# A change to a kernel

A Trainium2 kernel in raw Bass. Each change is traced through the code before it is run; then its result is given, and at the end why.

## The inputs

From the reference program:

~~~python
kernel_name = 'mk_adj_resnorm_d4_adj_r2_9172c1'
~~~

The reference program's inputs, by name, type and shape:

~~~text
x: float32 [4096, 128]
adj: float32 [4096, 4096]
L0_gnn_kernel: float32 [128, 128]
L0_gnn_bias: float32 [128]
L0_gnn_beta: float32 [4096]
L1_gnn_W1: float32 [128, 20]
L1_gnn_b1: float32 [20]
L1_gnn_W2: float32 [20, 20]
L1_gnn_b2: float32 [20]
L1_gnn_W3: float32 [20, 128]
L1_gnn_b3: float32 [128]
L2_gnn_W: float32 [128, 128]
L2_gnn_b: float32 [128]
L3_gnn_W_l: float32 [128, 128]
L3_gnn_W_r: float32 [128, 128]
L3_gnn_W_h: float32 [128, 128]
L3_gnn_W_g: float32 [128, 128]
L3_gnn_gamma: float32 [1]
~~~

## The kernel

This version passes the check below. Parts that the changes do not touch are left out, as marked.

~~~python
from contextlib import ExitStack
import numpy as np
from collections import namedtuple
import concourse.bass as bass
from concourse import mybir
F32 = mybir.dt.float32
F32R = mybir.dt.float32r
ALU = mybir.AluOpType
ACT = mybir.ActivationFunctionType
AX_X = mybir.AxisListType.X
P = 128
N = 4096
D = 128
H = 20
HA = H + 1
NB = N // P
CB = 4
CW = CB * P
NC = NB // CB
GB = 2
NG = NB // GB
TW = GB * CW
NSWEEP = 6
NARROW = (1, 2, 3)
FLAT = (0, 1, 2, 3)
S4, S5 = 4, 5
RAW = 8
HL = 4
XP = 4
EPS = 1e-5
SQRT_GUARD = 1e-8
GQ = N // CW
KP = NB // 2
PW = 2 * CW
NT = GQ * KP
SUB_AT = 18
# ... lines 37 to 43 stand in the diff
    "h1": (1, 2), "dinv0": (0,), "deg": (0,), "inv": (0,), "dg2": (0,), "t1": (0, 3, 4),
    "resid": (0, 3), "b3": (3,), "lb": (3,), "bst": (0, 3, 4), "agg": (0, 3, 4), "var": (0, 3, 4), "std": (0, 3, 4),
    "rc": (0, 3, 4), "rstd": (0, 3, 4), "norm": (0, 3, 4), "xt": (0, 3), "ht": (5,), "uw": (0, 1, 2),
    "vw": (3,), "xfin": (5,), "mm1": range(6), "rr": (0,), "mm2": (1, 2), "tx": (0, 3), "mu": (0, 3),
}
def summed(s):
    return "t1" if s == 4 else "resid"
def done(stage, s, r):
    return r + (1 + NC * sum(q < s for q in STAGES[stage]))
ORDER = (tuple(range(NC)), tuple(reversed(range(NC))), tuple(range(NC)), tuple(reversed(range(NC))))
AHEAD = (1, 2, 2)
LATE = (0, 1, 2, 3)
FILL = {4: (4, 5), 5: (5,)}
KEPT = tuple((c, c + 1) if c + 1 < NC else (c, c - 1) for c in range(NC))
# ... lines 58 to 60 left out
def joined(s, c, d):
    return s < len(AHEAD) and used(s, c, d) and ORDER[s].index(c) - ORDER[s].index(d) >= AHEAD[s]
# ... lines 63 to 66 left out
def order_of(s, c):
# ... lines 68 to 70 left out
    if s == 0:
# ... lines 72 to 76 left out
        last = [c - 1]
    else:
        last = [d for d in (c + 1, c - 1, c) if d in mine and d in KEPT[c]]
        if s == 1:
            mine.reverse()
    mine = [d for d in mine if d not in last] + last
# ... lines 83 to 120 left out
def sums_through(c, n):
    return sum(len(PLAIN[q]) - 1 for q in range(c)) + max(PLAIN[c].index(n), 1)
def split_no_0(c, n):
    return SPLIT_LIST.index((c, n))
STORES = [(s, r) for s in FLAT for r in range(NC) if any(i.fused for i in ITEMS[s, r])]
def row_end(s, r):
    return [(q, t) for q, t in sorted(ITEMS) if q == 0 or ITEMS[q, t][-1].kept].index((s, r)) + 1
def stored(s, c):
    return STORES.index((s, ORDER[s].index(c))) + 1 if (s, ORDER[s].index(c)) in STORES else 0
def same_bank(s, r):
    return max((n + 1 for n, (q, t) in enumerate(STORES) if (q, t) < (s, r) and t % 2 == r % 2), default=0)
def build(nc, adj_s, x_dram, beta_in, ident_in, comb_in, w, out):
    with ExitStack() as ctx:
        def sb(name, shape, dt=F32, on=ctx):
            return on.enter_context(nc.sbuf_tensor(name, shape, dt))
# ... lines 136 to 143 left out
        w3 = sb("w3", [P, D])
        w_l2 = sb("w_l2", [P, D])
        w_q, w_k, w_h, w_g = (sb(n, [P, D]) for n in ("w_q", "w_k", "w_h", "w_g"))
        bias0 = sb("bias0", [P, D])
        bias3, bias_l2 = sb("bias3", [P, D]), sb("bias_l2", [P, D])
        b1, b2 = sb("b1", [H, 1]), sb("b2", [H, 1])
        gamma = sb("gamma", [P, 1])
        beta = sb("beta", [P, NB])
        dinv = sb("dinv", [P, NB])
        sq, deg, inv, dg2 = (sb(n, [P, CB]) for n in ("sq", "deg", "inv", "dg2"))
        stats = sb("stats", [P, CB, 6])
        mv = sb("mv", [P, CB, 2])
        ve, std, rstd, nmr = (sb(n, [P, CB]) for n in ("ve", "std", "rstd", "nmr"))
# ... lines 157 to 165 stand in the diff
        o_s = sb("o_s", [P, CW])
        o_s_rest = sb("o_s_rest", [P, NB * HA - CW])
        with ExitStack() as narrow:
            kept_x = sb("kept_x", [P, 4, TW], F32, narrow)
        with ExitStack() as early:
            t0_hi = sb("t0_hi", [P, HL, TW], F32R, early)
        xf = sb("xf", [P, NB * D])
        with ExitStack() as swp:
            with ExitStack() as narrow:
                kept_s = sb("kept_s", [P, 4, TW], F32, narrow)
            st_hi = sb("st_hi", [P, NB * D], F32R, swp)
            with ExitStack() as narrow:
                kept_l = sb("kept_l", [P, 4, TW], F32, narrow)
            st_lo = sb("st_lo", [P, NB * D], F32R, swp)
            raw = sb("raw", [P, RAW, TW], F32, swp)
            with ExitStack() as narrow:
# ... lines 182 to 184 left out
            with ExitStack() as narrow:
                kept_e = sb("kept_e", [P, 4, TW], F32, narrow)
            with ExitStack() as early:
                x_hi = sb("x_hi", [P, NB * D], F32R, early)
            st5_hi = sb("st5_hi", [P, NB * D], F32R, swp)
            with ExitStack() as early:
                x_lo = sb("x_lo", [P, NB * D], F32R, early)
            with ExitStack() as narrow:
                kept_late = sb("kept_late", [P, 4, TW], F32, narrow)
            st5_lo = sb("st5_lo", [P, NB * D], F32R, swp)
            sums = sb("sums", [P, NC, CW], F32, swp)
            at = sb("at", [P, CW], F32, swp)
            xb = sb("xb", [P, CW], F32, swp)
            xt = sb("xt", [P, CW], F32, swp)
            xs = sb("xs", [P, CW], F32, swp)
            bx = sb("bx", [P, CW], F32, swp)
            rsum = sb("rsum", [P, TW], F32, swp)
# ... lines 202 to 210 stand in the diff
                ring = sb("ring", [P, RING, PW], F32, plain)
            ring_lo = sb("ring_lo", [P, RING, PW], F32R, att)
            bt = sb("bt", [P, CW], F32, att)
            q_hi = sb("q_hi", [P, 2, CW], F32R, att)
            q_lo = sb("q_lo", [P, 2, CW], F32R, att)
            k0_hi = sb("k0_hi", [P, CW], F32R, att)
            k0_lo = sb("k0_lo", [P, CW], F32R, att)
            m4, lrec, lg = (sb(n, [P, CB], F32, att) for n in ("m4", "lrec", "lg"))
            stats_a = sb("stats_a", [P, CB, 6], F32, att)
            ve_a, std_a, rstd_a, nmr_a = (sb(n, [P, NB], F32, att) for n in ("ve_a", "std_a", "rstd_a", "nmr_a"))
        h_b = rsum[:, 0:NB * H]
        row_folded = sums[:, 0, :]
        row_picker = comb[:, H:HA]
        w_t = bx
        w_qk, w_hg = k0, w_l2
        acc01 = ctx.enter_context(nc.psum_tensor("acc01", [P, PW], F32))
        acc = [acc01[:, 0:CW], acc01[:, CW:PW]]
        rs01 = ctx.enter_context(nc.psum_tensor("rs01", [P, PW], F32))
        e0, e1 = bank("e0"), bank("e1")
        e23 = ctx.enter_context(nc.psum_tensor("e23", [P, PW], F32))
        e2, e3 = e23[:, 0:CW], e23[:, CW:PW]
        ahead = [rs01[:, 0:CW], rs01[:, CW:PW]]
# ... lines 233 to 237 left out
        const_in, memset_done, out_done = sem("const_in"), sem("memset_done"), sem("out_done")
# ... lines 239 to 249 left out
        (wt_mm, wt_done, wt_mean, wt_scaled, wt_centred, qk_mm, qk_done, q_mm, q_hi_done,
         q_lo_done, k_hi_done, k_lo_done, v1_done, vh_done, vl_done, s_mm, s_copied, s_maxed,
         folded, mt_mm, m4_done, diag_done, row_mm, subbed, exped, ph_done, pl_done, pv_mm,
         bt_done, out_mm, lrec_done, lg_done, o1_done, o2_done, sa_done, mva_done, fin_ve,
         fin_std, fin_rc, fin_nmr, fin_x, fin_xa, l_mm) = (sem(n) for n in (
            "wt_mm wt_done wt_mean wt_scaled wt_centred qk_mm qk_done q_mm q_hi_done "
            "q_lo_done k_hi_done k_lo_done v1_done vh_done vl_done s_mm s_copied s_maxed "
            "folded mt_mm m4_done diag_done row_mm subbed exped ph_done pl_done pv_mm "
            "bt_done out_mm lrec_done lg_done o1_done o2_done sa_done mva_done fin_ve "
            "fin_std fin_rc fin_nmr fin_x fin_xa l_mm").split())
        def cols(t, c, width=CW):
            return t[:, c * width:(c + 1) * width] if isinstance(c, int) else t[:, bass.ds(c * width, width)]
# ... lines 262 to 298 left out
        def wait_slot(sp, s, c, g):
            if s == S4 and first(c) and g < RAW:
                sp.wait_ge(pe_tile, ring_through(T_WIDE - RAW + g))
            else:
                sp.wait_ge(lo_done, lo_no(s, c, g) - (RAW - 1))
        def wait_ring(sp, seq):
# ... lines 305 to 307 left out
            for c in range(NC):
                for n, i in enumerate(ITEMS[0, c]):
                    if i.seq == t:
                        if i.fused:
                            sp.wait_ge(pe_tile, JOINT_AT[c, n])
                            return
                        if (c, n) in SPLIT_LIST:
                            sp.wait_ge(lo_done, split_no_0(c, n) + 1)
                        else:
                            sp.wait_ge(pe_tile, SPLIT_AT[c, n])
                        sp.wait_ge(sum_done, sums_through(c, n))
                        return
            sp.wait_ge(pe_tile, ring_through(t))
# ... lines 321 to 325 left out
        def kept_tile(c, d, h):
            n = 2 * KEPT[c].index(d) + h
# ... lines 328 to 337 left out
                eng.wait_ge(res_in, 64 * (c - len(LATE) + 1))
            elif s == 1 and c in LATE:
                eng.wait_ge(late_in[c], 64)
        def group(t, g):
            return t[:, g * GB * D:(g + 1) * GB * D]
        def block_of(t, b):
            return t[:, b * D:(b + 1) * D]
        def ticks(tick):
            for t in range(NT + LAG):
                tick(t)
        def slot(n):
            return ring[:, n % RING, :]
        def key_block(b):
# ... lines 351 to 360 stand in the diff
        TURNED = {r: [q for q in range(NC) if (q + 1 if q > 3 else q + 2) == r] for r in range(NC)}
        S4_PREPARED = {0: 2, 1: 1, 14: 0}
        LN_PARTS = ((0, NB - CB), (NB - CB, NB))
        ACT_FIRST, DVE_FIRST, ACT_SECOND = (0, 6), (6, 20), (20, NB - CB)
        DVE_LAST, ACT_LAST = (NB - CB, NB - 2), (NB - 2, NB)
        RESULT = (ACT_FIRST + ("fin_xa", 1), DVE_FIRST + ("fin_x", 1), ACT_SECOND + ("fin_xa", 2),
                  DVE_LAST + ("fin_x", 2), ACT_LAST + ("fin_xa", 3))
        def score_bank(t):
            return (rs01, e23, acc01)[t % 3] if t < KP - 1 else (e23, rs01)[t % 2]
        def same_bank_earlier(t):
            if t < 3:
                return None
            return t - 3 if t <= KP else t - 2
# ... lines 374 to 388 left out
        def h_blocks(s, c):
            if s == 2:
                return blocks(cols(h_b, c, CB * H))
            return blocks(cols(h_a, c, CB * HA))[:, :, 0:H]
        def alone(eng):
            eng.sem_inc(past_wait, 1)
        def wait_h(eng, s, d):
            eng.wait_ge(S["uw"], done("uw", s, ORDER[s].index(d)))
        block = ctx.enter_context(nc.Block())
        @block.sync
        def _(sp):
# ... lines 400 to 403 left out
            def load_kept(c):
                if c > len(LATE):
                    sp.wait_ge(res_in, 64 * (c - len(LATE)))
                for d in KEPT[c]:
                    for h in range(2):
                        sp.dma_start(kept_tile(c, d, h), tile(c, 2 * d + h)).then_inc(res_in, 16)
            def load_late():
                sp.wait_ge(pe_acc, NC)
                for c in reversed(LATE):
                    for d in KEPT[c]:
                        for h in range(2):
                            sp.dma_start(kept_tile(c, d, h), tile(c, 2 * d + h)).then_inc(late_in[c], 16)
            def flat(s, r):
# ... lines 417 to 419 left out
                for n, i in enumerate(ITEMS[s, r]):
                    g = 2 * i.d + i.h
                    if s == 0 and c == 0 and n % (NG // XP) == 0:
                        part_no = g * XP // NG
                        sp.dma_start(cols(x, part_no, NB * D // XP),
                                     cols(x_dram, part_no, NB * D // XP)).then_inc(x_in[part_no], 16)
                    if i.kept:
                        continue
                    if i.seq == first_of_1 + RAW:
                        load_late()
                    wait_ring(sp, i.seq)
                    sp.dma_start(raw[:, i.seq % RAW, :], tile(c, g)).then_inc(raw_in[i.seq % RAW], 16)
            first_of_1 = min(i.seq for r in range(NC) for i in ITEMS[1, r] if not i.kept)
            def step(s, c, par):
                if s in FLAT:
                    flat(s, c)
                    return
                for g in range(NG):
                    wait_slot(sp, s, c, g)
                    k = slot_no(s, c, g)
                    sp.dma_start(raw[:, k, :], tile(c, group_no(s, c, g))).then_inc(raw_in[k], 16)
# ... lines 441 to 447 stand in the diff
            pool.wait_ge(first_in, 16 * len(consts_first))
            pool.wait_ge(x_in[0], 16)
            def keep_old_x(s, c):
                if s == 5:
                    if first(c):
                        pool.wait_ge(S[summed(4)], done(summed(4), 4, NC - 1))
                    else:
                        pool.wait_ge(S["xfin"], done("xfin", 5, c) - 1)
                        pool.wait_ge(S["mm1"], done("mm1", 5, c) - 1)
                    pool.wait_ge(S["norm"], done("norm", 4, NC - 1))
                else:
                    if not (s == 0 and first(c)):
# ... lines 460 to 465 left out
                if s == 0:
                    nc.gpsimd.tensor_tensor(blocks(xb[:, :]), blocks(cols(x, c)), over_blocks(bias0[:, :]),
                                            ALU.add).then_inc(S["xb"], 1)
                else:
                    nc.gpsimd.tensor_copy(xb[:, :], cols(x, row(s, c))).then_inc(S["xb"], 1)
            def first_row(c):
                for n in range(NG):
# ... lines 473 to 477 left out
                    if n == 5:
# ... lines 479 to 481 left out
                        nc.gpsimd.tensor_tensor(blocks(bx[:, :]), blocks(cols(x, c)), spread(cols(beta, c, CB)),
                                                ALU.mult).then_inc(S["bx"], 1)
            def step(s, c, par):
                if s == 0:
                    first_row(c)
                    return
                ps, pc = before(s, c)
                if ps in STAGES["xb"]:
                    keep_old_x(ps, pc)
            chunks(pool, step)
            keep_old_x(5, NC - 1)
            def add_one(j):
                part = cols(x, j, 2 * CW)
# ... lines 495 to 511 stand in the diff
            def stationary_hi(d):
                act.wait_ge(S["vw"], done("vw", 3, ORDER[3].index(d)))
                nc.scalar.activation(cols(st_hi, d), cols(v, d), ACT.Copy).then_inc(st_hi_done, 1)
            def stationary5_hi(d):
                act.wait_ge(S["norm"], done("norm", 4, d))
                nc.scalar.activation(cols(st5_hi, d), cols(x, d), ACT.Copy).then_inc(st5_hi_done, 1)
            def evacuate(s, c, par):
                if s in NARROW:
                    return
                if s == 0:
                    act.wait_ge(pe_acc, c + 1)
                else:
# ... lines 524 to 526 left out
                nc.scalar.activation(at[:, :], acc[par][:, :], ACT.Copy).then_inc(S["at"], 1)
            def store_ahead(s, r):
# ... lines 529 to 533 left out
                nc.scalar.activation(sums[:, row(s, r), :], ahead[r % 2], ACT.Copy).then_inc(sums_done, 1)
            def second(s, c):
# ... lines 536 to 542 left out
                elif s == 5:
                    act.wait_ge(S["mm1"], done("mm1", s, c))
                    nc.scalar.activation(cols(v, c), e2[:, :], ACT.Copy).then_inc(S["ht"], 1)
# ... lines 546 to 549 left out
            def normalise(s, c):
                if s in STAGES["norm"]:
                    act.wait_ge(S["rstd"], done("rstd", s, c))
                    here = cols(x, row(s, c))
                    for b in range(CB):
                        i = nc.scalar.activation(block_of(here, b), block_of(xs, b), ACT.Identity,
                                                 bias=nmr[:, b:b + 1], scale=rstd[:, b:b + 1])
                    i.then_inc(S["norm"], 1)
            def transposed(s, c):
                if s in STAGES["xt"]:
# ... lines 560 to 562 left out
                    nc.scalar.activation(xt[:, :], e2[:, :], ACT.Copy).then_inc(S["xt"], 1)
            def next_h(s, c):
                if s in STAGES["uw"]:
# ... lines 566 to 569 left out
                    nc.scalar.activation(h_blocks(s + 1, row(s, c)), blocks(e3[:, 0:CB * H]),
                                         ACT.Copy).then_inc(S["uw"], 1)
            def operand_hi(part):
                act.wait_ge(x_in[part], 16)
                nc.scalar.activation(cols(x_hi, part, NB * D // XP), cols(x, part, NB * D // XP),
                                     ACT.Copy).then_inc(x_hi_done, 1)
            def first_row(c):
                for n, i in enumerate(ITEMS[0, c]):
                    if c == 0 and n % (NG // XP) == 0:
                        operand_hi(n * XP // NG)
                    if n in SPLIT_0[c]:
# ... lines 581 to 584 left out
                        nc.scalar.activation(t0_hi[:, u % HL, :], tile_of(0, c, i), ACT.Copy).then_inc(hi_done, 1)
# ... lines 586 to 627 left out
            def step(s, c, par):
# ... lines 629 to 635 left out
                for g in range(NG):
# ... lines 637 to 646 left out
                    nc.scalar.activation(t_hi[:, g % HL, :], raw[:, k, :], ACT.Copy).then_inc(hi_done, 1)
# ... lines 648 to 659 left out
                if s == 5 and first(c):
                    act.wait_ge(wt_mm, 1)
                    nc.scalar.activation(w_t[:, 0:3 * D], e1[:, 0:3 * D], ACT.Copy).then_inc(wt_done, 1)
                if s == 5 and isinstance(c, int) and c == 1:
                    act.wait_ge(qk_mm, 1)
                    nc.scalar.activation(w_qk[:, :], e1[:, 0:D], ACT.Copy)
                    nc.scalar.activation(w_hg[:, :], e1[:, D:2 * D], ACT.Copy).then_inc(qk_done, 1)
                    nc.scalar.activation(k0_hi[:, :], cols(v, 0), ACT.Copy).then_inc(k_hi_done, 1)
                    query_hi(0)
            def keys_hi(c):
                act.wait_ge(S["ht"], done("ht", 5, c))
                nc.scalar.activation(cols(k_hi, c - 1), cols(v, c), ACT.Copy).then_inc(k_hi_done, 1)
            def query_hi(i):
                act.wait_ge(q_mm, i + 1)
                nc.scalar.activation(q_hi[:, i % 2, :], query_bank(i)[:, :], ACT.Copy).then_inc(q_hi_done, 1)
            for dst, src in consts_first:
                nc.scalar.dma_start(dst[:, :], src).then_inc(first_in, 16)
            chunks(act, step)
            evacuate(5, NC - 1, 1)
            def values_hi(j):
                k = SPLIT[j]
                act.wait_ge(v1_done, 2 * k * D // (2 * CW) + 1)
                nc.scalar.activation(v_hi[:, j, :], x[:, 2 * k * D:2 * (k + 1) * D], ACT.Copy).then_inc(vh_done, 1)
# ... lines 683 to 694 stand in the diff
                    act.wait_ge(pv_mm, t - RING + 1)
                nc.scalar.activation(slot(t), score_bank(t)[:, :], ACT.Copy).then_inc(s_copied, 1)
            def evacuate_weighted(i):
                act.wait_ge(pv_mm, (i + 1) * KP)
                if i > 0:
                    act.wait_ge(out_mm, i)
                nc.scalar.activation(bt[:, :], acc[i % 2][:, :], ACT.Copy).then_inc(bt_done, 1)
            def last_deviation(part):
                a, b = LN_PARTS[part]
                act.wait_ge(fin_ve, part + 1)
                nc.scalar.activation(std_a[:, a:b], ve_a[:, a:b], ACT.Sqrt).then_inc(fin_std, 1)
# ... lines 706 to 712 stand in the diff
                i, after = ends(t)
                if 0 <= t - EXP_AT < NT:
                    exponent(t - EXP_AT)
                if t < NT:
                    copy_scores(t)
                if t == 0:
                    second(5, NC - 1)
                if t == 2:
                    keys_hi(NC - 1)
                if i is not None and after == 1:
                    evacuate_weighted(i)
                if t < NT - KP and t % KP == KP - 6:
                    query_hi(t // KP + 1)
                if 11 <= t < 11 + NSPLIT:
# ... lines 727 to 730 left out
            evacuate_weighted(GQ - 1)
# ... lines 732 to 735 left out
        def _(dve):
# ... lines 737 to 759 left out
            def operand_lo(part):
                dve.wait_ge(x_hi_done, part + 1)
                nc.vector.tensor_tensor(cols(x_lo, part, NB * D // XP), cols(x, part, NB * D // XP),
                                        cols(x_hi, part, NB * D // XP).bitcast(F32), ALU.subtract).then_inc(x_lo_done, 1)
            def remainder(c, n):
                u = split_no_0(c, n)
                dve.wait_ge(hi_done, u + 1)
                nc.vector.tensor_tensor(t_lo[:, u % HL, :], tile_of(0, c, ITEMS[0, c][n]),
                                        t0_hi[:, u % HL, :].bitcast(F32), ALU.subtract).then_inc(lo_done, 1)
            def first_row(c):
                for n in range(NG):
# ... lines 771 to 774 left out
                    if n in PLAIN[c][1:]:
                        row_sum(c, PLAIN[c].index(n))
# ... lines 777 to 787 left out
            def stationary_lo(d):
                dve.wait_ge(st_hi_done, ORDER[3].index(d) + 1)
                nc.vector.tensor_tensor(cols(st_lo, d), cols(v, d), cols(st_hi, d).bitcast(F32),
                                        ALU.subtract).then_inc(st_lo_done, 1)
            def stationary5_lo(d):
                dve.wait_ge(st5_hi_done, d + 1)
                nc.vector.tensor_tensor(cols(st5_lo, d), cols(x, d), cols(st5_hi, d).bitcast(F32),
                                        ALU.subtract).then_inc(st5_lo_done, 1)
# ... lines 796 to 809 left out
            def degrees(s, c):
# ... lines 811 to 813 left out
                nc.vector.tensor_tensor(deg[:, :], e1[:, 0:CB], cols(beta, c, CB), ALU.add).then_inc(S["deg"], 1)
# ... lines 815 to 818 left out
                nc.vector.reciprocal(cols(dinv, c, CB), dg2[:, :]).then_inc(S["dinv0"], 1)
            def residual_1(s, c):
                if s in STAGES["t1"]:
# ... lines 822 to 836 left out
                    else:
                        dve.wait_ge(S["xb"], done("xb", s, c))
                        scale = cols(dinv, c, CB)
                        for b in range(CB):
                            i = nc.vector.scalar_tensor_tensor(
                                out=block_of(xs, b), in0=block_of(e0, b), scalar=scale[:, b:b + 1],
                                in1=block_of(xb, b), op0=ALU.mult, op1=ALU.add)
                        i.then_inc(S["t1"], 1)
            def residual_2(s, c):
# ... lines 846 to 853 left out
                elif s == 5:
                    dve.wait_ge(S["mm1"], done("mm1", s, c))
                    dve.wait_ge(S["xb"], done("xb", s, c))
                    nc.vector.tensor_tensor(cols(xf, c), e0[:, :], xb[:, :], ALU.add).then_inc(S["xfin"], 1)
            def statistics(s, c):
                if s in STAGES["bst"]:
                    dve.wait_ge(S[summed(s)], done(summed(s), s, c))
                    for b in range(CB):
                        i = nc.vector.bn_stats(stats[:, b, :], block_of(xs, b))
# ... lines 863 to 877 left out
            def laplacian_h(r):
                dve.wait_ge(S["mu"], done("mu", 3, r))
                c = row(3, r)
                here = blocks(cols(v, c))
                nc.vector.tensor_tensor(here, blocks(e3[:, :]), over_blocks(bias_l2[:, :]), ALU.add).then_inc(S["lb"], 1)
                dve.wait_ge(S["lb"], done("lb", 3, r))
                nc.vector.tensor_tensor(here, here, spread(cols(dinv, c, CB)), ALU.mult).then_inc(S["vw"], 1)
# ... lines 885 to 907 left out
            def step(s, c, par):
# ... lines 909 to 916 left out
                for g in range(NG):
# ... lines 918 to 923 left out
                    nc.vector.tensor_tensor(t_lo[:, k, :], raw[:, slot_no(s, c, g), :],
                                            t_hi[:, k, :].bitcast(F32), ALU.subtract).then_inc(lo_done, 1)
# ... lines 926 to 943 left out
                if s == 5 and isinstance(c, int) and c == 1:
                    dve.wait_ge(k_hi_done, 1)
                    nc.vector.tensor_tensor(k0_lo[:, :], cols(v, 0), k0_hi[:, :].bitcast(F32),
                                            ALU.subtract).then_inc(k_lo_done, 1)
                    query_lo(0)
            def keys_lo(c):
                dve.wait_ge(k_hi_done, c + 1)
                nc.vector.tensor_tensor(cols(k_lo, c - 1), cols(v, c), cols(k_hi, c - 1).bitcast(F32),
                                        ALU.subtract).then_inc(k_lo_done, 1)
            def centre_weights():
                dve.wait_ge(wt_done, 1)
                nc.vector.reduce_sum(w_mean[:, :], w_t[:, 2 * D:3 * D], AX_X).then_inc(wt_mean, 1)
                dve.wait_ge(wt_mean, 1)
                nc.vector.tensor_scalar(w_mean[:, :], w_mean[:, :], 1.0 / D, None, ALU.mult).then_inc(wt_scaled, 1)
                dve.wait_ge(wt_scaled, 1)
                nc.vector.tensor_tensor(w_t[:, 2 * D:3 * D], w_t[:, 2 * D:3 * D],
                                        w_mean[:, 0:1].broadcast_to([P, D]), ALU.subtract).then_inc(wt_centred, 1)
            def query_lo(i):
                dve.wait_ge(q_hi_done, i + 1)
# ... lines 963 to 973 stand in the diff
                if k == 0:
                    dve.wait_ge(folded, i)
                    nc.vector.tensor_copy(peak[:, :], score_bank(t)[:, :]).then_inc(s_maxed, 1)
                else:
                    dve.wait_ge(s_maxed, t)
                    nc.vector.tensor_tensor(peak[:, :], score_bank(t)[:, :], peak[:, :], ALU.max).then_inc(s_maxed, 1)
                if k == KP - 1:
                    dve.wait_ge(s_maxed, t + 1)
                    if i > 0:
                        dve.wait_ge(mt_mm, i)
                    nc.vector.tensor_tensor(folded_peak[:, :], peak[:, 0:CW], peak[:, CW:PW],
                                            ALU.max).then_inc(folded, 1)
# ... lines 986 to 990 left out
            def subtract(n):
                i, k = divmod(n, KP)
# ... lines 993 to 995 left out
                part = blocks(slot(n), 2)
                nc.vector.tensor_tensor(part, part, row, ALU.subtract).then_inc(subbed, 1)
# ... lines 998 to 1002 left out
            def finish_add(i):
# ... lines 1004 to 1008 left out
                nc.vector.tensor_tensor(cols(xf, i), o_s[:, :], cols(xf, i), ALU.add).then_inc(o2_done, 1)
            def finish_stats(i):
                dve.wait_ge(o2_done, i + 1)
                for b in range(CB):
                    n = nc.vector.bn_stats(stats_a[:, b, :], block_of(xf, i * CB + b))
# ... lines 1014 to 1018 left out
                n.then_inc(mva_done, 1)
            mva = mv_all[:, :].rearrange("p (b t) -> p b t", t=2)
            def last_variance(part):
                a, b = LN_PARTS[part]
                dve.wait_ge(mva_done, b // CB)
                nc.vector.tensor_scalar(ve_a[:, a:b], mva[:, a:b, 1], EPS, None, ALU.add).then_inc(fin_ve, 1)
            def last_scales(part):
                a, b = LN_PARTS[part]
                dve.wait_ge(fin_std, part + 1)
                nc.vector.reciprocal(rstd_a[:, a:b], std_a[:, a:b]).then_inc(fin_rc, 1)
                dve.wait_ge(fin_rc, part + 1)
                nc.vector.scalar_tensor_tensor(out=nmr_a[:, a:b], in0=mva[:, a:b, 0], scalar=-1.0,
                                               in1=rstd_a[:, a:b], op0=ALU.mult, op1=ALU.mult).then_inc(fin_nmr, 1)
# ... lines 1032 to 1056 stand in the diff
                if i is not None and after == 3 + later:
                    finish_add(i)
                if i is not None and after == 4 + later:
                    finish_stats(i)
            ticks(tick)
            last_variance(0)
            last_scales(0)
            last_norm(*DVE_FIRST)
            finish_sums(GQ - 1)
            finish_add(GQ - 1)
            finish_stats(GQ - 1)
            last_variance(1)
            last_scales(1)
            last_norm(*DVE_LAST)
        @block.tensor
        def _(pe):
            pe.wait_ge(memset_done, 4)
            mm = nc.tensor.matmul
            def epilogue_1(s, c, par):
                pe.wait_ge(S["at"], done("at", s, c))
                if s == 0:
# ... lines 1078 to 1080 left out
                    for b in range(CB):
                        mm(e0[:, b * D:(b + 1) * D], block_of(at, b), k0[:, :], start=True, stop=True)
                    if stored(0, c):
                        pe.wait_ge(sums_done, stored(0, c))
                    for b in range(CB):
                        i = mm(e1[:, b:b + 1], block_of(row_folded, b), ones_f[:, 0:1], start=True,
                               stop=not stored(0, c))
                        if stored(0, c):
                            i = mm(e1[:, b:b + 1], block_of(sums[:, c, :], b), row_picker, start=False, stop=True)
                elif s in (1, 2):
                    i = mm(e2[:, :], comb[:, :], at[:, :], start=True, stop=True)
                elif s == 3:
                    for b in range(CB):
                        i = mm(block_of(e0, b), block_of(at, b), w3[:, :], start=True, stop=True)
                else:
# ... lines 1096 to 1101 left out
                    for b in range(CB):
                        i = mm(e0[:, b * D:(b + 1) * D], block_of(at, b), ident[:, :], is_transpose=True,
                               start=True, stop=True)
                    if s == 5:
# ... lines 1106 to 1108 left out
                        for b in range(CB):
                            i = mm(e2[:, b * D:(b + 1) * D], block_of(xb, b), ident[:, :], is_transpose=True,
                                   start=True, stop=True)
                i.then_inc(S["mm1"], 1)
            def epilogue_2(s, c):
                if s in (1, 2):
                    pe.wait_ge(S["h1"], done("h1", s, c))
                    pe.wait_ge(S["uw"], done("uw", s, c) - 1)
                    for b in range(CB):
                        i = mm(e3[:, b * H:(b + 1) * H], xt[0:H, b * P:(b + 1) * P],
                               w2[:, :] if s == 1 else ident[0:H, 0:H], start=True, stop=True)
                    i.then_inc(S["mm2"], 1)
            def epilogue_3(s, c):
                if s in (0, 3):
                    pe.wait_ge(S["norm"], done("norm", s, c))
                    here = cols(x, row(s, c))
                    for b in range(CB):
                        i = mm(e2[:, b * D:(b + 1) * D], block_of(here, b), ident[:, :], is_transpose=True,
                               start=True, stop=True)
                    i.then_inc(S["tx"], 1)
            def epilogue_4(s, c):
                if s in (0, 3):
# ... lines 1131 to 1139 left out
                    for b in range(CB):
                        i = mm(e3[:, b * wide:(b + 1) * wide], block_of(xt, b), rhs[:, :], start=True, stop=True)
                    i.then_inc(S["mu"], 1)
            def turn_weights():
                for n, t in enumerate((w_q, w_k, w_h)):
                    i = mm(block_of(e1, n), t[:, :], ident[:, :], is_transpose=True, start=True, stop=True)
                i.then_inc(wt_mm, 1)
            def fold_weights():
                pe.wait_ge(wt_centred, 1)
                mm(block_of(e1, 0), block_of(w_t, 0), block_of(w_t, 1), start=True, stop=True)
                mm(block_of(e1, 1), block_of(w_t, 2), w_g[:, :], start=True, stop=True).then_inc(qk_mm, 1)
            def query(i):
# ... lines 1152 to 1158 left out
                mm(query_bank(i)[:, :], w_qk[:, :], cols(v, i), start=True, stop=True).then_inc(q_mm, 1)
            def first_sweep(c, par):
# ... lines 1161 to 1165 left out
                for n, i in enumerate(items):
# ... lines 1167 to 1169 left out
                    if n in SPLIT_0[c]:
# ... lines 1171 to 1175 left out
                        for b, m in blocks_of:
                            mm(a[:, :], block_of(x_hi, b), hi[:, m], start=(n == 0 and m.start == 0), stop=False)
                            mm(a[:, :], block_of(x_lo, b), hi[:, m], start=False, stop=False)
                        pe.wait_ge(lo_done, u + 1)
                        for b, m in blocks_of:
                            k = mm(a[:, :], block_of(x_hi, b), lo[:, m], start=False, stop=False)
                    else:
                        wait_tile(pe, 0, c, i)
                        for b, m in blocks_of:
                            k = mm(a[:, :], block_of(x, b), tile_of(0, c, i)[:, m],
                                   start=(n == 0 and m.start == 0), stop=False)
                    k.then_inc(pe_tile, 1)
                    if i.fused and i.h == 1:
# ... lines 1189 to 1191 left out
                        for b in range(CB):
                            t = tile_of(0, c, items[n - 1 + b // GB])
                            k = mm(f[32 * b:32 * b + HA, :], cols(h_a, i.d * CB + b, HA),
# ... lines 1195 to 1207 left out
                for n in range(CB):
                    m = mm(block_of(a, n), block_of(bx, n), ident[:, :], start=False, stop=(n == CB - 1))
                m.then_inc(pe_acc, 1)
            def fill(n):
# ... lines 1212 to 1217 left out
                for d in FILL[c]:
                    wait_h(pe, 0, d)
                    for b in range(CB):
                        t = kept_tile(c, d, b // GB)
                        m = mm(o[32 * b:32 * b + H, :], h_block(1, d * CB + b),
# ... lines 1223 to 1251 left out
            def products(s, r, n):
# ... lines 1253 to 1263 left out
                for j in range(GB):
                    b, k = i.d * CB + i.h * GB + j, 32 * (2 * i.h + j)
                    m = mm(a[k:k + H, :], h_block(s, b), t[:, j * CW:(j + 1) * CW],
                           start=(i.d == items[0].d), stop=(i.d == items[-1].d))
                if i.fused:
                    for j in range(GB):
                        b, k = i.d * CB + i.h * GB + j, 32 * (2 * (1 - i.h) + j)
                        m = mm(f[k:k + H, :], h_block(s + 1, b), t[:, j * CW:(j + 1) * CW],
# ... lines 1272 to 1306 left out
            def wide_sweep(s, c, par):
# ... lines 1308 to 1312 left out
                for g in range(NG):
                    k, gg = g % HL, group_no(s, c, g)
                    hi, lo = t_hi[:, k, :], t_lo[:, k, :]
                    if first(c) and g % 2 == 0:
                        if s == S4:
                            pe.wait_ge(st_lo_done, ORDER[3].index(gg // 2) + 1)
# ... lines 1319 to 1321 left out
                    for j in range(GB):
                        b, m = gg * GB + j, slice(j * CW, (j + 1) * CW)
                        mm(a[:, :], block_of(st_h, b), hi[:, m], start=(g == 0 and j == 0), stop=False)
                        mm(a[:, :], block_of(st_l, b), hi[:, m], start=False, stop=False)
                    pe.wait_ge(lo_done, lo_no(s, c, g) + 1)
                    for j in range(GB):
                        b, m = gg * GB + j, slice(j * CW, (j + 1) * CW)
                        i = mm(a[:, :], block_of(st_h, b), lo[:, m], start=False,
# ... lines 1330 to 1345 left out
            def scores(t):
                i, k = divmod(t, KP)
# ... lines 1348 to 1359 left out
                for u in range(2):
                    o = score_bank(t)[:, u * CW:(u + 1) * CW]
                    kh, kl = key_block(2 * k + u)
                    mm(o, kh, qh, start=True, stop=False)
                    mm(o, kh, ql, start=False, stop=False)
                    n = mm(o, kl, qh, start=False, stop=True)
                n.then_inc(s_mm, 1)
            def transpose_peak(i):
                pe.wait_ge(folded, i + 1)
                for b in range(CB):
                    n = mm(block_of(free_banks[i % 2], b), block_of(folded_peak, b), ident[:, :],
                           is_transpose=True, start=True, stop=True)
                n.then_inc(mt_mm, 1)
            def peak_row(i):
                pe.wait_ge(m4_done, i + 1)
                for b in range(CB):
                    n = mm(block_of(free_banks[i % 2], b), m4[:, b:b + 1].broadcast_to([P, P]), ident[:, :],
                           is_transpose=True, start=True, stop=True)
                n.then_inc(row_mm, 1)
            def weighted(n):
                i, k = divmod(n, KP)
                pe.wait_ge(exped, n + 1)
                if i == 0 and k % 4 == 0:
                    pe.wait_ge(v1_done, k // 4 + 1)
# ... lines 1384 to 1398 stand in the diff
                               start=False, stop=(k == KP - 1 and u == 1))
                    r.then_inc(pv_mm, 1)
                    return
                for u in range(2):
                    b = 2 * k + u
                    r = mm(o, block_of(x, b), slot(n)[:, u * CW:(u + 1) * CW], start=(b == 0), stop=(b == NB - 1))
                r.then_inc(pv_mm, 1)
            def out_proj(i):
                pe.wait_ge(bt_done, i + 1)
                for b in range(CB):
                    n = mm(acc[i % 2][:, b:b + 1], block_of(bt, b), ones_d[:, 0:1], start=True, stop=True)
                n.then_inc(l_mm, 1)
                for b in range(CB):
                    n = mm(block_of(free_banks[i % 2], b), block_of(bt, b), w_hg[:, :], start=True, stop=True)
                n.then_inc(out_mm, 1)
            def tick(t):
                i, after = ends(t)
                if t < NT:
# ... lines 1417 to 1428 stand in the diff
                    query(t // KP + 1)
            ticks(tick)
            out_proj(GQ - 1)
INPUTS = ["beta", "L0_gnn_kernel", "L0_gnn_bias", "L1_gnn_W1", "L1_gnn_b1", "L1_gnn_W2", "L1_gnn_b2", "L1_gnn_b3",
          "L2_gnn_W", "L2_gnn_b", "L3_gnn_W_l", "L3_gnn_W_r", "L3_gnn_W_h", "L3_gnn_W_g",
          "L3_gnn_gamma"]
def kernel(**inputs):
    import concourse.bacc as bacc
    from concourse.bass_utils import run_bass_kernel_spmd
    nc = bacc.Bacc("TRN2", target_bir_lowering=False, num_devices=1, dynamic_dma_scratch_size=4096)
    adj = np.asarray(inputs["adj"]).reshape(P, NC, CB, P, NG, GB).transpose(1, 4, 3, 5, 2, 0)
    arrays = {
        "adj_s": np.ascontiguousarray(adj).reshape(NC * NG, P, TW),
        "x": np.ascontiguousarray(inputs["x"]).reshape(P, NB * D),
        "beta": np.ascontiguousarray(inputs["L0_gnn_beta"]).reshape(P, NB),
# ... lines 1444 to 1453 left out
    out = nc.dram_tensor("out", (P, NB * D), F32, kind="ExternalOutput").ap()
# ... lines 1455 to 1457 left out
~~~

## The check

Each version is built for the chip and then run in the instruction-level simulator with its race detector on. The run must end, and the outputs must be finite and agree with the reference within bounds. A version can fail by a data race, a semaphore race, a deadlock, NaN or inf, wrong values, a read of memory that it has not written, or a refusal by the build. The simulator fills memory that was never written with NaN and refuses most reads of bytes that still belong to an earlier tile.

## Change 1, to the kernel above

~~~diff
--- before.py
+++ after.py
@@ -37,7 +37,10 @@
 EXP_AT = 19
 LAG = 21
 RING = 22
-SPLIT = tuple(range(1, KP, 2))
+SPLIT = tuple(k for k in range(KP) if k % 4)
+HALF = tuple(range(1, KP, 2))
+SPLIT_PAIRS = [n for n in range(NT) if n % KP in (SPLIT if n // KP < GQ - 2 else HALF)]
+NPH = 3
 NSPLIT = len(SPLIT)
 STAGES = {
     "xb": (0, 3, 4, 5), "bx": (0,), "at": range(6), "sq": (0,),
@@ -157,9 +160,13 @@
         mv_all = sb("mv_all", [P, NB * 2])
         w_mean = sb("w_mean", [P, 1])
         ones_d = sb("ones_d", [P, 1])
+        with ExitStack() as last:
+            x_lo_v = sb("x_lo_v", [P, NB * D], F32R, last)
         x = sb("x", [P, NB * D])
         with ExitStack() as narrow:
             kept_v = sb("kept_v", [P, 4, TW], F32, narrow)
+        with ExitStack() as last:
+            v_lo_more = sb("v_lo_more", [P, KP // 4, 2 * D], F32R, last)
         v = sb("v", [P, NB * D])
         with ExitStack() as narrow:
             h_a = sb("h_a", [P, NB * HA], F32, narrow)
@@ -202,9 +209,8 @@
         with ExitStack() as att:
             k_hi = sb("k_hi", [P, N - CW], F32R, att)
             k_lo = sb("k_lo", [P, N - CW], F32R, att)
-            p_hi = sb("p_hi", [P, 2, PW], F32R, att)
+            p_hi = sb("p_hi", [P, NPH, PW], F32R, att)
             v_hi = sb("v_hi", [P, NSPLIT, 2 * D], F32R, att)
-            v_lo = sb("v_lo", [P, NSPLIT, 2 * D], F32R, att)
             peak = sb("peak", [P, PW], F32, att)
             folded_peak = sb("folded_peak", [P, CW], F32, att)
             with ExitStack() as plain:
@@ -351,10 +357,10 @@
             if b < CB:
                 return block_of(k0_hi, b), block_of(k0_lo, b)
             return block_of(k_hi, b - CB), block_of(k_lo, b - CB)
+        def value_lo(k):
+            return v_lo_more[:, k // 4, :] if k % 2 == 0 else cols(x_lo_v, k, 2 * D)
         def split_no(n):
-            return n // KP * NSPLIT + SPLIT.index(n % KP)
-        def split_pair(m):
-            return m // NSPLIT * KP + SPLIT[m % NSPLIT]
+            return SPLIT_PAIRS.index(n)
         def ends(t):
             i, r = divmod(t - (KP - 1) - LAG, KP)
             return i if 0 <= i < GQ else None, r
@@ -441,7 +447,7 @@
             chunks(sp, step)
             for a, b, by, count in RESULT:
                 sp.wait_ge({"fin_x": fin_x, "fin_xa": fin_xa}[by], count)
-                sp.dma_start(out[:, a * D:b * D], v[:, a * D:b * D]).then_inc(out_done, 16)
+                sp.dma_start(out[:, a * D:b * D], xf[:, a * D:b * D]).then_inc(out_done, 16)
             sp.wait_ge(out_done, 16 * len(RESULT))
         @block.gpsimd
         def _(pool):
@@ -495,17 +501,28 @@
                 nc.gpsimd.tensor_tensor(blocks(part, NC), blocks(part, NC),
                                         ones_f[:, :].unsqueeze(1).broadcast_to([P, NC, D]),
                                         ALU.add).then_inc(v1_done, 1)
+            def values_lo(j):
+                k = SPLIT[j]
+                pool.wait_ge(vh_done, j + 1)
+                if k % 2 == 0:
+                    pool.wait_ge(q_mm, 2)
+                nc.gpsimd.tensor_tensor(value_lo(k), x[:, 2 * k * D:2 * (k + 1) * D],
+                                        v_hi[:, j, :].bitcast(F32), ALU.subtract).then_inc(vl_done, 1)
             def weights_lo(n):
                 m = split_no(n)
                 pool.wait_ge(ph_done, m + 1)
-                nc.gpsimd.tensor_tensor(ring_lo[:, n % RING, :], slot(n), p_hi[:, m % 2, :].bitcast(F32),
+                nc.gpsimd.tensor_tensor(ring_lo[:, n % RING, :], slot(n), p_hi[:, m % NPH, :].bitcast(F32),
                                         ALU.subtract).then_inc(pl_done, 1)
             pool.wait_ge(pe_tile, tile_no(S5, NC - 1, NG - 1) + 1)
             pool.wait_ge(S["xb"], done("xb", 5, NC - 1))
             for j in range(NC // 2):
                 add_one(j)
+            for j in range(min(NSPLIT, 9)):
+                values_lo(j)
             for n in range(NT):
-                if n % KP in SPLIT:
+                if 9 <= n + 7 < NSPLIT:
+                    values_lo(n + 7)
+                if n in SPLIT_PAIRS:
                     weights_lo(n)
         @block.scalar
         def _(act):
@@ -683,12 +700,12 @@
             def exponent(n):
                 act.wait_ge(subbed, n + 1)
                 nc.scalar.activation(slot(n), slot(n), ACT.Exp).then_inc(exped, 1)
-                if n % KP in SPLIT:
+                if n in SPLIT_PAIRS:
                     m = split_no(n)
                     act.wait_ge(exped, n + 1)
-                    if m > 1:
-                        act.wait_ge(pv_mm, split_pair(m - 2) + 1)
-                    nc.scalar.activation(p_hi[:, m % 2, :], slot(n), ACT.Copy).then_inc(ph_done, 1)
+                    if m >= NPH:
+                        act.wait_ge(pv_mm, SPLIT_PAIRS[m - NPH] + 1)
+                    nc.scalar.activation(p_hi[:, m % NPH, :], slot(n), ACT.Copy).then_inc(ph_done, 1)
             def copy_scores(t):
                 act.wait_ge(s_mm, t + 1)
                 if t >= RING:
@@ -706,7 +723,7 @@
             def last_norm(part, a, b):
                 act.wait_ge(fin_nmr, part + 1)
                 for n in range(a, b):
-                    i = nc.scalar.activation(block_of(v, n), block_of(xf, n), ACT.Identity,
+                    i = nc.scalar.activation(block_of(xf, n), block_of(xf, n), ACT.Identity,
                                              bias=nmr_a[:, n:n + 1], scale=rstd_a[:, n:n + 1])
                 i.then_inc(fin_xa, 1)
             def tick(t):
@@ -963,11 +980,6 @@
                 nc.vector.tensor_tensor(q_lo[:, i % 2, :], query_bank(i)[:, :], q_hi[:, i % 2, :].bitcast(F32),
                                         ALU.subtract).then_inc(q_lo_done, 1)
             chunks(dve, step)
-            def values_lo(j):
-                k = SPLIT[j]
-                dve.wait_ge(vh_done, j + 1)
-                nc.vector.tensor_tensor(v_lo[:, j, :], x[:, 2 * k * D:2 * (k + 1) * D],
-                                        v_hi[:, j, :].bitcast(F32), ALU.subtract).then_inc(vl_done, 1)
             def maximum(t):
                 i, k = divmod(t, KP)
                 dve.wait_ge(s_copied, t + 1)
@@ -1032,25 +1044,23 @@
                 dve.wait_ge(fin_nmr, part + 1)
             def last_norm(a, b):
                 for n in range(a, b):
-                    i = nc.vector.tensor_scalar(block_of(v, n), block_of(xf, n), rstd_a[:, n:n + 1],
+                    i = nc.vector.tensor_scalar(block_of(xf, n), block_of(xf, n), rstd_a[:, n:n + 1],
                                                 nmr_a[:, n:n + 1], ALU.mult, ALU.add)
                 i.then_inc(fin_x, 1)
             def tick(t):
                 i, after = ends(t)
                 if 0 <= t - SUB_AT < NT:
                     subtract(t - SUB_AT)
+                if t < NT:
+                    maximum(t)
                 if t % KP == 0 and 0 < t <= NT:
                     diagonal(t // KP - 1)
-                if t < NT:
-                    maximum(t)
                 if t == 1:
                     residual_2(5, NC - 1)
                 if t == 4:
                     keys_lo(NC - 1)
                 if t < NT - KP and t % KP == KP - 6:
                     query_lo(t // KP + 1)
-                if 12 <= t < 12 + NSPLIT:
-                    values_lo(t - 12)
                 later = 7 if i == GQ - 2 else 0
                 if i is not None and after == 2 + later:
                     finish_sums(i)
@@ -1384,15 +1394,15 @@
                 if k == 0 and i > 1:
                     pe.wait_ge(lrec_done, i - 1)
                 o = acc[i % 2][:, :]
-                if k in SPLIT:
+                if n in SPLIT_PAIRS:
                     j, m = SPLIT.index(k), split_no(n)
                     if i == 0:
                         pe.wait_ge(vl_done, j + 1)
                     pe.wait_ge(ph_done, m + 1)
                     for u in range(2):
-                        vh, ph = block_of(v_hi[:, j, :], u), p_hi[:, m % 2, u * CW:(u + 1) * CW]
+                        vh, ph = block_of(v_hi[:, j, :], u), p_hi[:, m % NPH, u * CW:(u + 1) * CW]
                         mm(o, vh, ph, start=(k == 0 and u == 0), stop=False)
-                        mm(o, block_of(v_lo[:, j, :], u), ph, start=False, stop=False)
+                        mm(o, block_of(value_lo(k), u), ph, start=False, stop=False)
                     pe.wait_ge(pl_done, m + 1)
                     for u in range(2):
                         r = mm(o, block_of(v_hi[:, j, :], u), ring_lo[:, n % RING, u * CW:(u + 1) * CW],
@@ -1417,12 +1427,12 @@
                     scores(t)
                 if t == 0:
                     epilogue_1(5, NC - 1, 1)
+                if 0 <= t - LAG < NT:
+                    weighted(t - LAG)
                 if t % KP == 0 and 0 < t <= NT:
                     transpose_peak(t // KP - 1)
                 if t % KP == 1 and 1 < t <= NT + 1:
                     peak_row(t // KP - 1)
-                if 0 <= t - LAG < NT:
-                    weighted(t - LAG)
                 if i is not None and after == 2:
                     out_proj(i)
                 if t < NT - KP and t % KP == KP - 6:
~~~

### Trace

1. The diff, hunk by hunk.
- Constants: SPLIT grows to k % 4 != 0, and HALF, SPLIT_PAIRS and NPH=3 are new.
- SBUF: `x_lo_v` is opened and closed before `x`, and `v_lo_more` before `v`. `p_hi` goes from 2 to 3 slots and `v_hi` to 12 entries; `v_lo` is removed.
- Helpers: `value_lo` is added and `split_no` now indexes SPLIT_PAIRS.
- The output DMA reads `xf`, and both `last_norm`s write `xf` in place.
- `values_lo` moves from DVE to Pool; `weights_lo` uses m % NPH.
- ACT `exponent` waits for the pair three back.
- DVE `maximum` goes before `diagonal`, and PE `weighted` before `transpose_peak`/`peak_row`.

2. Constants. KP=16, GQ=8, NT=128. SPLIT = 1,2,3,5,6,7,9,10,11,13,14,15, so NSPLIT=12. HALF is the 8 odd k, all in SPLIT. SPLIT_PAIRS holds 6·12+2·8 = 88 entries. `SPLIT.index(k)` is therefore legal for every split n, including i=6,7. k=0 is never split and still starts the group; k=15 is always split and carries the stop.

3. Space. `v_lo` gave 8·256·4 = 8192 bytes per partition. `p_hi` gains 1024·4 = 4096 and `v_hi` gains 4·256·4 = 4096, so the net is zero and `peak` keeps its offset. `x_lo_v` has the same 16 KiB as `x`, and `v_lo_more` takes 4 KiB of `v`'s first columns. Both scopes close before the next allocation, so nothing grows.

4. Does the overlay destroy live data in `x`? `x_lo_v` shares the bytes of `x`. `value_lo(k)` for odd k is columns 256k to 256k+255, exactly the input `x[:, 2 * k * D:2 * (k + 1) * D]`, so the subtraction is element for element in place. After that, odd pairs are read only through `v_hi` and `value_lo`, since odd k is split in every i. Plain reads of `x` are k%4==0 for i<6 and all even k for i=6,7. Even k=2,6,10,14 write `v_lo_more` slots 0 to 3 instead, so those originals survive.

5. Are earlier readers of `x` finished? The Pool waits on `pe_tile` for the last tile of sweep 5 before `add_one`, which already rewrites `x`. ACT's `values_hi(j)` waits on `v1_done` at k//4+1 and reads `x`; the Pool's `pool.wait_ge(vh_done, j + 1)` follows that read. Pool arithmetic uses SBUF operands only, and its output is typed F32R like `ring_lo`.

6. Is `v` still live under `v_lo_more`? It covers 1024 columns, `cols(v, 0)` and `cols(v, 1)`. Their readers are query(0), query(1), the key hi copies and the key lo subtractions. `pool.wait_ge(q_mm, 2)` follows query(1), issued at PE t=10, and the skill states that matmuls complete in program order. PE has by then issued scores(0) through scores(10), which consume key blocks 0 to 21, hi and lo, thus covering c=0 and c=1. The key waits inside `scores` are left out, but those operands come from the `v` reads. query(2) onward reads columns from 1024 up. The old final writes into `v` are gone, hence the `xf` output.

7. Could the Pool's wait on `q_mm` close a cycle? The Pool stops at j=1 (k=2) until PE t=10. The four `add_one`s precede that. Scores up to t=10 use ACT copies and DVE maxima, none of which printed lines tie to `vl_done`; weighted(1) first needs it at PE t=22. No circle there.

8. First Pool trips after that. j=0..8 need `vh_done` up to 9. With `values_hi` starting at ACT t=11, that is t=19. n=1: n+7=8, no extra, then weights_lo(1). n=2: values_lo(9), needing ACT t=20. n=3: values_lo(10), t=21. n=4: values_lo(11), t=22. ACT's first wait on `p_hi` is at exponent(5), ACT t=24, m=3, for pv_mm >= SPLIT_PAIRS[0]+1 = 2. By then ACT has issued every `values_hi`, so weights_lo(1) can run, weighted(1) at PE t=22 follows, and that wait is met.

9. Middle and last trips. Within SPLIT, m-3 names pair n-4: exponent(13) waits for weighted(9), PE t=30, while ACT stands at t=32. scores(30) uses the bank of t=28, already copied and maximised. In the HALF part, n=127 has m=87 and waits for the pair of m=84, n=121; earlier on all queues. At the boundary n=97, m=72, the wait names m=69, n=93. Each is behind ACT's point, so no wait looks forward.

10. Is `p_hi` reuse complete across its readers? PE and Pool both read slot m%3. PE waits `pl_done` at m+1 before its last products, and `pv_mm` comes after them, so the ACT wait covers both readers. `ring_lo` shares the ring's bytes and its slot is refilled by `copy_scores` after pv_mm >= t-21, so the 22-deep reuse is also closed.

11. Does v_hi's growth reach older data? The att region begins where st_hi lay: p_hi is at 28–40 KiB and v_hi at 40–52 KiB, over st_lo and raw slots. ACT writes v_hi after `s_mm`, which is after PE consumed all sweep-5 `lo_done` work; those raw reads are ordered.

12. Reordering. At t=16 DVE now runs maximum(16) before diagonal(0). maximum(16) copies into `peak`, while PE's transpose reads `folded_peak`. maximum(16) needs s_copied 17, from scores(16), which PE issues before transpose_peak(0). At t=32 weighted(11) needs exponent(11), ACT t=30, subtract(11) at DVE t=29. At t=33 peak_row(1) needs diagonal(1), DVE t=32, after maximum(32) on scores(32). All lead backwards. Some of `diagonal`'s body is left out, so its scratch cannot be checked.

13. The later DVE writers act after `pv_mm`-driven work, where PE has waited on `v1_done`. Nothing printed loses an order.

14. Final `xf` in place. last_norm part 0 touches blocks 0–27; finish_add(7) touches 28–31. `fin_nmr` stands after the statistics of the blocks normalised, and ACT and DVE ranges are disjoint. DMAs wait on `fin_x`/`fin_xa` with no later writer of those blocks.

15. Weighing. The riskiest access is the Pool writing `v_lo_more` over `v` columns 0 and 1; `pool.wait_ge(q_mm, 2)` closes it, with key readers ordered through scores before query(1). The in-place `x_lo_v` closes by `vh_done`. Added splitting drops only the lo·lo term. Small doubt stays with the left-out lines of `diagonal` and `scores`. The forecast is a pass.

Verdict before the run: it passes the check (chance of passing: 83 in 100).

### Result

The version passed the check. It also gave the right result on a Trainium2 chip.

## Why change 1 passed

A near version read memory that it had not written, or went out of bounds:

~~~text
RuntimeError: Attempt to read data for sbuf tensor x (id: 40) accessed memory that's potentially conflicting with
  - x_lo_v (line 138, 
~~~

From that version to this one (the hunks that bear on the fault; 4 others are left out):

~~~diff
--- before.py
+++ after.py
@@ -166,4 +166,6 @@
         with ExitStack() as narrow:
             kept_v = sb("kept_v", [P, 4, TW], F32, narrow)
+        with ExitStack() as last:
+            v_lo_more = sb("v_lo_more", [P, KP // 4, 2 * D], F32R, last)
         v = sb("v", [P, NB * D])
         with ExitStack() as narrow:
@@ -356,4 +358,6 @@
                 return block_of(k0_hi, b), block_of(k0_lo, b)
             return block_of(k_hi, b - CB), block_of(k_lo, b - CB)
+        def value_lo(k):
+            return v_lo_more[:, k // 4, :] if k % 2 == 0 else cols(x_lo_v, k, 2 * D)
         def split_no(n):
             return SPLIT_PAIRS.index(n)
@@ -501,5 +505,7 @@
                 k = SPLIT[j]
                 pool.wait_ge(vh_done, j + 1)
-                nc.gpsimd.tensor_tensor(cols(x_lo_v, k, 2 * D), x[:, 2 * k * D:2 * (k + 1) * D],
+                if k % 2 == 0:
+                    pool.wait_ge(q_mm, 2)
+                nc.gpsimd.tensor_tensor(value_lo(k), x[:, 2 * k * D:2 * (k + 1) * D],
                                         v_hi[:, j, :].bitcast(F32), ALU.subtract).then_inc(vl_done, 1)
             def weights_lo(n):
@@ -716,5 +724,5 @@
                 act.wait_ge(fin_nmr, part + 1)
                 for n in range(a, b):
-                    i = nc.scalar.activation(block_of(v, n), block_of(xf, n), ACT.Identity,
+                    i = nc.scalar.activation(block_of(xf, n), block_of(xf, n), ACT.Identity,
                                              bias=nmr_a[:, n:n + 1], scale=rstd_a[:, n:n + 1])
                 i.then_inc(fin_xa, 1)
~~~

The riskiest place is `x_lo_v`, which lies over `x`. Writing a remainder there destroys the value pair it was computed from. That is safe only for pairs never read plainly afterwards.

For i<6 the split pairs are k%4≠0. For i=6 and 7 they are `HALF`, the odd k. Pairs k=2, 6, 10 and 14 are therefore split six times, then read plainly through `block_of(x, b)`.

The line that keeps this right is `return v_lo_more[:, k // 4, :] if k % 2 == 0 else cols(x_lo_v, k, 2 * D)`. Odd pairs are split in every i and may be overwritten; the four even pairs go to `v_lo_more` slots 0 to 3.

The near version wrote `cols(x_lo_v, k, 2 * D)` for every split k. Its message names a read of `x` conflicting with `x_lo_v`. The reader is not named; likely it is the plain matmul of n=98 (i=6, k=2). The rule, from the message and the check, is that most reads of bytes last written under another tile are refused. Such a run on a chip would take remainders as values; not run.

The new home lies over `cols(v, 0)` and `cols(v, 1)`; `pool.wait_ge(q_mm, 2)` puts it after query(1), their last printed PE reader.

The trace in hindsight. The forecast was right. Step 4 decided it: odd pairs are overwritten, and even ones survive for i=6 and 7.

Step 15, "The in-place `x_lo_v` closes by `vh_done`", is incomplete: the near version had that wait and failed; it also takes the even branch of `value_lo`, which step 4 had named.

Step 7, "The Pool stops at j=1 (k=2) until PE t=10", is false on step 8's own reading: `vh_done` holds the Pool at j=0 until ACT t=11, after `copy_scores(11)` has waited for scores(11), which PE issues after query(1).

The other counts hold (88 pairs, net zero bytes, m=72 waiting for n=93). Steps 6, 8 and 12 leaned on left-out lines of `scores`, the ACT tick and `diagonal`; the pass leaves no failure there in the simulator, and the chip result was right.

To carry over. When remainders are written in place over their source and the set of split pairs differs between iterations, list for each pair every later plain read of the source, through the last iterations. A wait on the earlier reader does not protect those reads.
